# A change to a kernel

A Trainium2 kernel in Tile. Each change is traced through the code before it is run; then its result is given, and at the end why.

## The inputs

From the reference program:

~~~python
kernel_name = 'mk_seq_preln_d1_jaxref_r4_9ed6d1'
_drawn_inputs = setup_inputs
def setup_inputs(seed: int=0):
    np.random.seed(seed)
    _w = jnp.asarray
    def _L0_attn_setup():
        import jax, jax.numpy as jnp
        import numpy as np
        DIM = 256
        HEADS = 16
        DIM_HEAD = 64
        DIM_INNER = HEADS * DIM_HEAD
        def rms_norm(x, gamma):
            eps = 1e-12
            norm = jnp.maximum(jnp.linalg.norm(x, axis=-1, keepdims=True), eps)
            return x / norm * x.shape[-1] ** 0.5 * (gamma + 1.0)
        key = jax.random.key(seed)
        k1, k2, k3 = jax.random.split(key, 3)
        x = jax.random.normal(k1, (2, 512, DIM), dtype=jnp.float32)
        gamma = jnp.zeros((DIM,), dtype=jnp.float32)
        w_qkv = jax.random.normal(k2, (DIM, DIM_INNER * 3), dtype=jnp.float32) * DIM ** (-0.5)
        w_out = jax.random.normal(k3, (DIM_INNER, DIM), dtype=jnp.float32) * DIM_INNER ** (-0.5)
        return {'x': x, 'gamma': gamma, 'w_qkv': w_qkv, 'w_out': w_out}
    _L0_attn_in = _L0_attn_setup()
    def _L0_ffn_setup():
        import jax, jax.numpy as jnp
        import numpy as np
        NUM_EXPERTS = 8
        TOP_K = 2
        key = jax.random.key(seed)
        ks = jax.random.split(key, 4)
        B, S, H, F = (4, 1024, 256, 1024)
        x = jax.random.normal(ks[0], (B, S, H), dtype=jnp.float32)
        router_w = jax.random.normal(ks[1], (H, NUM_EXPERTS), dtype=jnp.float32) * 0.02
        w1 = jax.random.normal(ks[2], (H, F), dtype=jnp.float32) * 0.02
        b1 = jnp.zeros((F,), dtype=jnp.float32)
        w2 = jax.random.normal(ks[3], (F, H), dtype=jnp.float32) * 0.02
        b2 = jnp.zeros((H,), dtype=jnp.float32)
        return {'x': x, 'router_w': router_w, 'w1': w1, 'b1': b1, 'w2': w2, 'b2': b2}
    _L0_ffn_in = _L0_ffn_setup()
    _d = {'L0_attn_x': _L0_attn_in['x'], 'L0_attn_gamma': _L0_attn_in['gamma'], 'L0_attn_w_qkv': _L0_attn_in['w_qkv'], 'L0_attn_w_out': _L0_attn_in['w_out'], 'L0_ffn_router_w': _L0_ffn_in['router_w'], 'L0_ffn_w1': _L0_ffn_in['w1'], 'L0_ffn_b1': _L0_ffn_in['b1'], 'L0_ffn_w2': _L0_ffn_in['w2'], 'L0_ffn_b2': _L0_ffn_in['b2']}
    _x0 = _d['L0_attn_x']
    _d['L0_attn_x'] = jax.random.normal(jax.random.fold_in(jax.random.key(seed), 1), (8, 512, 256), dtype=_x0.dtype)
    del _x0
    return _d
def setup_inputs(seed=0):
    import zlib
    import numpy as np
    out = dict(_drawn_inputs(seed))
    spreads = {'L0_attn_gamma': (0.0, 0.416), 'L0_ffn_b1': (0.0, 0.1), 'L0_ffn_b2': (0.0, 0.1)}
    factors = {'L0_ffn_router_w': 8.0}
    for name, (base, spread) in spreads.items():
        noise = np.random.default_rng([zlib.crc32(name.encode()), seed]).standard_normal(out[name].shape)
        drawn = base * np.exp(spread * noise) if base else spread * noise
        out[name] = jnp.asarray(drawn.astype(out[name].dtype))
    for name, factor in factors.items():
        out[name] = (out[name] * factor).astype(out[name].dtype)
    return out
~~~

## The kernel

This version passes the check below. Parts that the changes do not touch are left out, as marked.

~~~python
from contextlib import ExitStack
from math import log
import concourse.bass as bass
import concourse.tile as tile
from concourse import mybir
from concourse.bass import ts
from concourse.masks import make_identity
from concourse._compat import with_exitstack
F32 = mybir.dt.float32
F32R = mybir.dt.float32r
F16 = mybir.dt.float16
U32 = mybir.dt.uint32
AF = mybir.ActivationFunctionType
ALU = mybir.AluOpType
AX = mybir.AxisListType
PSUM = bass.MemoryType.PSUM
DRAM = bass.MemoryType.DRAM
HEADS = 16
DH = 64
LN_EPS = 1e-5
NORM_EPS = 1e-12
P = 128
KEEP = False
# ... lines 24 to 40 stand in the diff
    def __init__(self, tc, engine, on=False):
        self.tc, self.engine, self.on, self.last = tc, engine, on, None
        self.behind = False
    def __getattr__(self, name):
        method = getattr(self.engine, name)
        def issue(*args, **kw):
            i = method(*args, **kw)
            if self.on or self.behind:
                if self.last is not None:
                    self.tc.add_manual_dep(
                        i.ins, self.last.name,
# ... lines 52 to 82 left out
):
    nc = Core(tc)
    nc.keep_order(True)
    B, S, D = x.shape
    INNER = HEADS * DH
    NE = router_w.shape[1]
    NF = w1.shape[1] // P
    NT = S // P
    NC = D // P
    NP = HEADS // 2
    NTA = B * NT
    const = ctx.enter_context(tc.tile_pool(name="const", bufs=1))
    stat = ctx.enter_context(tc.tile_pool(name="stat", bufs=1))
    tiny = ctx.enter_context(tc.tile_pool(name="tiny", bufs=3))
    stage = ctx.enter_context(tc.tile_pool(name="stage", bufs=6))
    dram = ctx.enter_context(tc.tile_pool(name="dram", bufs=1, space=DRAM))
# ... lines 99 to 101 left out
    def load_x(b, queues=(nc.sync,)):
        xs[b] = const.tile([P, NT, D], F32, tag="x", name=f"x{b}", bufs=2)
        for i, q in enumerate(queues):
            rows = ts(i, NT // len(queues))
            q.dma_start(out=xs[b][:, rows, :], in_=xr[b][:, rows, :])
    def staged(name, src, eng, shape=(NC, 512)):
        t = stage.tile([P, *shape], F32, tag="stage", name=name)
        eng.dma_start(out=t, in_=src)
        return t
    wqkv_r = w_qkv.rearrange("(c p) f -> p c f", p=P)
    load_x(0, (nc.sync, nc.scalar))
    gam = const.tile([P, NC], F32, name="gam")
    nc.sync.dma_start(out=gam, in_=gamma.rearrange("(c p) -> p c", p=P))
    raw = {}
    for name, off, eng in (
        ("q0", 0, nc.scalar), ("k0", INNER, nc.sync), ("v0", 2 * INNER, nc.sync),
        ("v1", 2 * INNER + 512, nc.sync), ("q1", 512, nc.sync), ("k1", INNER + 512, nc.sync),
    ):
        raw[name] = staged(f"w_{name}", wqkv_r[:, :, off : off + 512], eng)
    load_x(1)
    w_r = const.tile([P, NC, NE], F32, name="w_r")
    b_1 = const.tile([P, NF], F32, name="b_1")
    b_2 = const.tile([P, D], F32, name="b_2")
    def load_small():
        nc.sync.dma_start(out=w_r, in_=router_w.rearrange("(c p) e -> p c e", p=P))
        nc.sync.dma_start(out=b_1, in_=b1.rearrange("(c p) -> p c", p=P))
        nc.sync.dma_start(out=b_2, in_=b2.partition_broadcast(P))
    ident = const.tile([P, P], F32, name="ident")
    make_identity(tc.nc, ident)
    halves = const.tile([P, 2, NT], F32, name="halves")
    nc.vector.memset(halves[:, 0, :], -0.5)
    nc.vector.memset(halves[:, 1, :], 0.5)
    ones = const.tile([P, P], F32R, name="ones")
# ... lines 135 to 142 stand in the diff
    def split(hi, lo, src, eng):
        nc.scalar.copy(hi, src)
        return lambda: eng.tensor_tensor(lo, src, hi.bitcast(F32), ALU.subtract)
    def part_qk(n, half, c):
        hs, cs = slice(half * 8, half * 8 + 8), ts("qk".index(n), DH)
        src = raw[f"{n}{half}"].rearrange("p c (h e) -> p c h e", e=DH)[:, c]
        return wqk[0][:, c, hs, cs], wqk[1][:, c, hs, cs], src
    x2d = [dram.tile([P, NT, D], F32, tag=f"x2_{b}", name=f"x2_{b}") for b in range(B)]
    yTd = [dram.tile([P, NC, 2, S], F32, tag=f"yT_{b}", name=f"yT_{b}") for b in range(B)]
# ... lines 152 to 172 stand in the diff
        def square_wv(c, j):
            if j not in wsq:
                wsq[j] = stage.tile([P, NC, 512], F32R, tag="stage", name=f"wsq{j}")
            nc.scalar.activation(
                wsq[j][:, c, :], raw[f"v{j}"][:, c, :], AF.Square, scale=gam1[:, c : c + 1]
            )
        def sum_wv(j):
            pn = bank(f"pn{j}")
            for i in range(4):
                for c in range(NC):
                    nc.tensor.matmul(
                        pn[:, 2 * i : 2 * i + 2], wsq[j][:, c, ts(i, P)], ones[:, 0:2],
# ... lines 185 to 187 left out
        def find_scales(j, pn):
# ... lines 189 to 193 left out
            v.tensor_scalar(u, u, 3, None, ALU.add)
            v.tensor_scalar(u, u, 1, None, ALU.logical_shift_right)
            s = stat.tile([P, 4], U32, name=f"s_{j}")
            v.tensor_scalar(s, u, -1, 202, ALU.mult, ALU.add)
            si = stat.tile([P, 4], U32, name=f"si_{j}")
            v.tensor_scalar(si, u, 52, None, ALU.add)
# ... lines 200 to 203 left out
        def place_scales(j):
            diag[j] = stage.tile([P, 4, P], F32R, tag="stage", name=f"dg{j}")
            for i in range(4):
                nc.scalar.activation(
                    diag[j][:, i, :], ident, AF.Copy, scale=scales[j][0][:, i : i + 1]
                )
        def spread_scales(j):
            ps = bank(f"ps{j}")
            for i in range(4):
                nc.tensor.matmul(ps[:, ts(i, P)], ones, diag[j][:, i, :], start=True, stop=True)
            return None, lambda: [scale_wv(c, j, ps) for c in range(NC)]
        def scale_wv(c, j, ps):
            rv = raw[f"v{j}"][:, c, :]
            nc.vector.tensor_tensor(rv, rv, ps, ALU.mult)
        def split_wv(c, j, eng):
            cols = ts(j, 512)
            return split(wv[0][:, c, cols], wv[1][:, c, cols], raw[f"v{j}"][:, c, :], eng)
        raw_o = {}
        def load_wo(j):
            wo_r = w_out.rearrange("(c p) d -> p c d", p=P)
            raw_o[j] = staged(f"w_o{j}", wo_r[:, ts(j, 4), :], nc.sync, (4, D))
        def split_wo(k):
            t = raw_o[k // 4][:, k % 4, :]
            nc.vector.tensor_scalar(t, t, scales[k // 4][1][:, k % 4 : k % 4 + 1], None, ALU.mult)
            return split(wo[0][:, k, :], wo[1][:, k, :], t, nc.vector)
        def split_wr():
            hi, lo = wr[:, :, 0:NE], wr[:, :, NE : 2 * NE]
            return split(hi, lo, w_r, nc.vector)
        norm1, norm2 = {}, {}
        def new_norm(norm, b, tag):
            norm[b] = [tiny.tile([P, NT], F32, tag=f"{n}{tag}", name=n) for n in ("nm", "ssq")]
        def square(nm, ssq, xt, t):
            sq = e_p.tile([P, D], F32, tag="e", name="sq")
            c = slice(t, t + 1)
            nc.scalar.activation(sq, xt[:, t, :], AF.Square, bias=nm[:, c], accum_out=ssq[:, c])
        def sums1(b, ts_):
# ... lines 240 to 242 left out
            nc.vector.tensor_reduce(nm, xs[b][:, ts_, :], AX.X, ALU.add)
            nc.vector.tensor_scalar_mul(nm, nm, -1.0 / D)
        def scale1(b):
            ssq = norm1[b][1]
            t = tiny.tile([P, 2, NT], F32, tag="pow1", name="pow1")
            nc.vector.tensor_scalar(t[:, 0, :], ssq, 1.0 / D, LN_EPS, ALU.mult, ALU.add)
# ... lines 249 to 258 left out
        def scale1_product(b):
            norm, rstd = norm1[b][2:]
            nc.vector.scalar_tensor_tensor(norm, rstd, float(D) ** 0.5, norm, ALU.mult, ALU.mult)
        SCALE1 = (scale1, scale1_length, scale1_floor, scale1_invert, scale1_product)
        xn = {}
        def normalize(norm, b, t, tag):
            if t == 0:
                xn[tag, b] = work.tile([P, NT, D], F32, tag="xn", name=f"{tag}{b}")
            nm, _, sc = norm[b][:3]
            c = slice(t, t + 1)
            nc.vector.tensor_scalar(
                xn[tag, b][:, t, :], xs[b][:, t, :], nm[:, c], sc[:, c], ALU.add, ALU.mult
            )
        def transpose_x(b, c):
            if c == 0:
                xnT[b] = work.tile([P, NC, 2, S], F32R, tag="xnT", name=f"xnT{b}")
            pt = bank("pt")
            for t in range(NT):
                nc.tensor.transpose(pt[:, ts(t, P)], xn["x", b][:, t, ts(c, P)], ident)
            g = gam1[:, c : c + 1]
            hi, lo = xnT[b][:, c, 0, :], xnT[b][:, c, 1, :]
            return (
                lambda: nc.scalar.activation(hi, pt, AF.Copy, scale=g),
                lambda: nc.vector.scalar_tensor_tensor(
                    lo, pt, g, hi.bitcast(F32), ALU.mult, ALU.subtract
                ),
            )
        PARTS = ((0, 0), (1, 0), (0, 1))
        def make_v(b, t, j):
            pm = bank("pv")
            k = 0
            for c in range(NC):
                for i, m in PARTS:
                    nc.tensor.matmul(
                        pm, xnT[b][:, c, i, ts(t, P)], wv[m][:, c, ts(j, 512)],
# ... lines 294 to 300 stand in the diff
                lambda: nc.vector.tensor_tensor(
                    vt[:, :, DH + 2 : VW], src, vt[:, :, 0:DH], ALU.subtract
                ),
            )
        def qkv(g):
            b, h = divmod(g, HEADS)
            pm = bank("pqk")
            k = 0
            for c in range(NC):
                for i, m in PARTS:
                    nc.tensor.matmul(
                        pm, wqk[m][:, c, h, :], xnT[b][:, c, i, :],
                        start=(k == 0), stop=(k == 3 * NC - 1),
# ... lines 314 to 388 stand in the diff
                O[g // 2] = o_p.tile([P, NT, P], F32, tag="O", name=f"O{g // 2}")
            nc.vector.tensor_tensor(
                O[g // 2][:, :, ts(h % 2, DH)], po.pop(g)[:, :, 0:DH],
                rden.to_broadcast([P, NT, DH]), ALU.mult,
            )
        def transpose_o(p):
            pt = bank("pot")
            for t in range(NT):
                nc.tensor.transpose(pt[:, ts(t, P)], O[p][:, t, :], ident)
            O.pop(p)
            OT[p] = stage.tile([P, 2, S], F32R, tag="stage", name=f"OT{p}")
            hi, lo = OT[p][:, 0, :], OT[p][:, 1, :]
            return (
                lambda: nc.scalar.copy(hi, pt),
                lambda: nc.vector.tensor_tensor(lo, pt, hi.bitcast(F32), ALU.subtract),
            )
        def project(b, half, t):
            pm = bank("pp")
            k = 0
            for p in range(half * NP // 2, (half + 1) * NP // 2):
                o = OT[b * NP + p]
                for i, m in PARTS:
                    nc.tensor.matmul(
                        pm[:, :D], o[:, i, ts(t, P)], wo[m][:, p, :],
                        start=(k == 0), stop=(k == 3 * NP // 2 - 1),
                    )
                    k += 1
            xt = xs[b][:, t, :]
            if half == 0:
                return None, lambda: nc.vector.tensor_tensor(xt, pm[:, :D], xt, ALU.add)
            if t == 0:
                new_norm(norm2, b, 2)
            nm = norm2[b][0][:, t : t + 1]
            def add():
# ... lines 423 to 429 stand in the diff
            square(*norm1[b][:2], xs[b], t)
        def square2(b, t):
            square(*norm2[b][:2], xs[b], t)
        def scale2(b):
            t = tiny.tile([P, NT], F32, tag="pow2", name="pow2")
            nc.vector.tensor_scalar(t, norm2[b][1], 1.0 / D, LN_EPS, ALU.mult, ALU.add)
            nc.gpsimd.tensor_tensor(t, t, halves[:, 0, :], ALU.pow)
            norm2[b].append(t)
        yTs, lgT = {}, {}
        def transpose_y(b, c):
            py = bank("py")
            for t in range(NT):
                nc.tensor.transpose(py[:, ts(t, P)], xn["y", b][:, t, ts(c, P)], ident)
            yT = stage.tile([P, 2, S], F32R, tag="stage", name=f"yT{b}_{c}")
            yTs[b, c] = yT
# ... lines 445 to 454 stand in the diff
            for c in range(NC):
                yT = yTs.pop((b, c))
                nc.tensor.matmul(
                    pl[0 : 2 * NE, :], wr[:, c, :], yT[:, 0, :],
                    start=(c == 0), stop=False, skip_group_check=True,
                )
                nc.tensor.matmul(
                    pl[0:NE, :], wr[:, c, 0:NE], yT[:, 1, :],
                    start=False, stop=(c == NC - 1), skip_group_check=True,
                )
            lgT[b] = e_p.tile([2 * NE, S], F32, tag="e", name="lgT")
            return lambda: nc.scalar.copy(lgT[b], pl[0 : 2 * NE, :]), None
        def transpose_logits(b):
            pr = bank("pr")
            for t in range(NT):
                nc.tensor.transpose(
                    pr[:, ts(t, 2 * NE)], lgT[b][:, ts(t, P)], ident[0 : 2 * NE, 0 : 2 * NE]
                )
            lg = tiny.tile([P, NT, 2 * NE], F32, tag="lg", name="lg")
# ... lines 474 to 476 left out
        def route(b):
            prob = tiny.tile([P, NT, NE], F32, tag="prob", name="prob")
            one = tiny.tile([P, NT, 1], F32, tag="one", name="one")
            best = tiny.tile([P, NT, 8], F32, tag="best", name="best")
# ... lines 481 to 484 left out
            return [
                lambda: v.tensor_tensor(
                    prob, lgs[b][:, :, 0:NE], lgs[b][:, :, NE : 2 * NE], ALU.add
                ),
                lambda: v.tensor_reduce(one, prob, AX.X, ALU.max),
                lambda: v.tensor_tensor(prob, prob, ones8, ALU.subtract),
                lambda: nc.scalar.activation(prob, prob, AF.Exp),
                lambda: v.tensor_reduce(one, prob, AX.X, ALU.add),
                lambda: v.reciprocal(one, one),
                lambda: v.tensor_tensor(prob, prob, ones8, ALU.mult),
                lambda: [best_of(t) for t in range(NT)],
                lambda: v.tensor_reduce(one, tops, AX.X, ALU.add),
                lambda: v.reciprocal(one, one),
                lambda: v.tensor_tensor(tops, tops, one.to_broadcast([P, NT, 2]), ALU.mult),
                lambda: v.tensor_reduce(comb[:, b, :], tops, AX.X, ALU.add),
            ]
        def both(fn, *args):
# ... lines 502 to 515 stand in the diff
            square(*norm1[0], xs[0], t)
        nc.vector.tensor_scalar_add(gam1, gam, 1.0)
        scale1(0)
        lows = [split(*part_qk("q", 0, c), nc.vector) for c in range(NC)]
        lows += [split(*part_qk("k", 0, c), nc.gpsimd) for c in range(NC)]
        for low in lows:
            low()
        for fn in SCALE1[1:]:
            fn(0)
        for t in range(NT):
            normalize(norm1, 0, t, "x")
        for c in range(NC):
            square_wv(c, 0)
        parts = [transpose_x(0, c) for c in range(NC)]
        for high, _ in parts:
            high()
# ... lines 532 to 579 stand in the diff
        def at(slot, pos, fn, *args):
            units.setdefault((slot, pos), []).append((fn, args))
        bits = ([], [])
        def bit(row, slot, fn, *args):
            bits[row].append((slot, fn, args))
        held = []
        def take(s, n=1):
            last = held[:]
            held.clear()
            for row in bits:
                for _ in range(n):
                    if row and row[0][0] <= s:
                        _, fn, args = row.pop(0)
                        nc.vector.behind, nc.scalar.behind = BV, BA
                        rest = fn(*args)
                        nc.vector.behind = nc.scalar.behind = False
                        if rest:
                            held.append(rest)
            for rest in last:
                rest()
        routes = {}
        def route_step(b, k):
            if k == 0:
                routes[b] = route(b)
            routes[b][k]()
        NH = B * HEADS
# ... lines 606 to 618 stand in the diff
                for t, slot in enumerate(SECOND):
                    at(s0 + 16 + slot // 1, "ab"[slot % 1 > 0], project, b, 1, t)
                    bit(1, s0 + 16 + slot + 0.5, square2, b, t)
                n = s0 + 16.5 + SECOND[-1]
                bit(1, n, scale2, b)
# ... lines 624 to 630 stand in the diff
                at(s0 + 16 + YT + 3, "a", transpose_logits, b)
                for k in range(12):
                    bit(1, s0 + 16 + RT, route_step, b, k)
                for t in range(NT if b else 0):
                    bit(0, s0 + SUMS[t], sums1, b + 1, slice(t, t + 1))
                    bit(0, s0 + SUMS[t], square1, b + 1, t)
                for fn in SCALE1:
                    bit(0, s0 + (SC if b else L1), fn, b + 1)
# ... lines 639 to 645 stand in the diff
                parts = fn(*args)
                if parts:
                    later.append(parts)
            return later
        def finish(later):
            for parts in later:
# ... lines 652 to 658 stand in the diff
                ffn_w[n] = const.tile(shape, F32R, tag=f"big{n - 1}", name=f"w{n}s")
            if n == 1:
                if j == 0:
                    ffn_raw[n] = work.tile([P, 2, NC, 512], F32, tag="xnT", name="w_1")
                t = ffn_raw[n][:, j]
                src = w1.rearrange("(c p) f -> p c f", p=P)[:, :, ts(j, 512)]
            else:
                pool, tag = ((const, "x"), (work, "xn"))[j]
                bufs = {"bufs": 2} if j == 0 else {}
                t = pool.tile([P, NT, D], F32, tag=tag, name=f"w_2{j}", **bufs)
                src = w2.rearrange("(c p) d -> p c d", p=P)[:, ts(j, 4), :]
            nc.sync.dma_start(out=t, in_=src)
            ffn_raw[n, j] = t
        def split_w(n, j, i, eng):
            w, t = ffn_w[n], ffn_raw[n, j]
            if n == 1:
                return split(w[:, 0, i, ts(j, 512)], w[:, 1, i, ts(j, 512)], t[:, i, :], eng)
            else:
                r, q = slice(4 * j + 2 * i, 4 * j + 2 * i + 2), slice(2 * i, 2 * i + 2)
                return split(w[:, 0, r, :], w[:, 1, r, :], t[:, q, :], eng)
        def both_w(*args):
            split_w(*args)()
        def load_y(b):
            yT[b] = []
            if b % 2:
                both_c = work.tile([P, NC, 2, S], F32R, tag="xnT", name=f"y_{b}")
            for c in range(NC):
                if b % 2:
                    t = both_c[:, c]
                else:
                    t = stage.tile([P, 2, S], F32R, tag="stage", name=f"y_{b}_{c}")
# ... lines 690 to 710 stand in the diff
                    nc.tensor.matmul(
                        ph, ffn_w[1][:, m, c, ts(f, P)], yT[b][c][:, i, :],
                        start=(k == 0), stop=(k == 3 * NC - 1),
                    )
                    k += 1
            h = e_p.tile([P, S], F32, tag="e", name="h")
            hi, lo = hs[b, f]
            def gelu():
                for dst in (h, hi):
                    nc.scalar.activation(dst, ph, AF.Gelu_apprx_tanh, bias=b_1[:, f : f + 1])
# ... lines 721 to 727 stand in the diff
                for i, m in PARTS:
                    nc.tensor.matmul(
                        pf[:, :D], hs[b, f][i][:, ts(t, P)], ffn_w[2][:, m, f, :],
                        start=(k == 0), stop=(k == 3 * NF - 1),
                    )
                    k += 1
            r = res[b][:, t, :]
            nc.vector.tensor_tensor(r, pf[:, :D], b_2, ALU.add)
            nc.vector.scalar_tensor_tensor(
                r, r, comb[:, b, t : t + 1], x2[b][:, t, :], ALU.mult, ALU.add
            )
            nc.sync.dma_start(out=outr[b][:, t, :], in_=r)
        for j in range(2):
            at(NH - 4, "d", load_w, 1, j)
            at(NH - 4, "d", load_w, 2, j)
        for n in (1, 2):
            for j in range(2):
                for i in range(2):
                    if n == 1:
                        bit(1, NH - 2 + j * 0.5, split_w, n, j, i, nc.vector)
        at(NH - 1, "d", load_y, 0)
        for c in range(NC):
            bit(0, 0, split, *part_qk("q", 1, c), nc.vector)
            bit(0, 0, split, *part_qk("k", 1, c), nc.gpsimd)
        bit(0, 4, split_wr)
        at(S1, "b", sum_wv, 1)
        bit(1, S1 + 1.1, place_scales, 1)
        at(S1 + 1, "b", spread_scales, 1)
        for c in range(NC):
            bit(1, S1 + 2.1, split_wv, c, 1, (nc.vector, nc.gpsimd)[c])
        for j in range(2):
            at(LW + LV * j, "d", load_wo, j)
        at(3, "d", load_small)
        for k in range(NP):
# ... lines 762 to 830 stand in the diff
        take(NH + 9)
        b = B - 1
        tail = []
        for t in range(NT):
            tail += [(both_w, 2, t // 2, t % 2, nc.vector), (both, project, b, 1, t)]
        tail += [(square2, b, t) for t in range(NT)] + [(scale2, b), None, None]
        tail += [(normalize, norm2, b, t, "y") for t in range(NT)] + [None, None]
        for c in range(NC):
            tail += [(both, transpose_y, b, c), None]
        tail += [(both, router_logits, b), None, None, (both, transpose_logits, b), None]
# ... lines 841 to 843 left out
        both(transpose_o, NH // 2 - 1)
        finish([first_rows])
        def step(fn, *args):
            fn(*args)
            if tail:
                item = tail.pop(0)
# ... lines 850 to 868 left out
def kernel(**inputs):
# ... lines 870 to 884 left out
    for i, (shape, dtype) in enumerate(_OUTS):
        dt = _mybir.dt.from_np(_np.dtype(dtype))
        args.append(nc.dram_tensor(f"out_{i}_dram", shape, dt, kind="ExternalOutput").ap())
# ... lines 888 to 890 left out
    got = tuple(r.results[0][f"out_{i}_dram"] for i in range(len(_OUTS)))
    return got[0]
~~~

## The check

Each version is built for the chip and then run in the instruction-level simulator with its race detector on. The run must end, and the outputs must be finite and agree with the reference within bounds. A version can fail by a data race, a semaphore race, a deadlock, NaN or inf, wrong values, a read of memory that it has not written, or a refusal by the build. The simulator fills memory that was never written with NaN and refuses most reads of bytes that still belong to an earlier tile. Tile gives a tile its slot at its first write; tiles of one tag take their slots in the order in which the code first writes them, while other ready work may be reordered; a deadlock over slots is found when the kernel is built.

## Change 1, to the kernel above

~~~diff
--- before.py
+++ after.py
@@ -24,17 +24,32 @@
 PIN = 127
 FREE = 3
 V1 = 4
+SPLIT = 1
+CP = 3
+CQ = lambda nc: nc.sync
+PVD = 2
+EB, SB, TB = 4, 2, 2
+PW = (3, 3, 3, 3)
+X = PVD - 2
+PIPE = 0
+OQ = lambda nc: nc.gpsimd
+LQ = lambda nc: nc.gpsimd
+TT = (0, 1)
+CPY = (1, 3)
 WARM = 40
-KEEPS = (False, False, False, False)
+KEEPS = (False,) * 4
 BV, BA = False, False
-FIRST, LAST_FIRST, SECOND = (9.5, 10.5, 11.5, 12), (12.5, 13.5, 14, 14.5), (2, 3.5, 4, 5.5)
-V_LOW, V_HIGH = (-2.5, -1.5, -1, 0), (1.5, 6, 7, 8)
-YT = 7
-SUMS, SC, NX, RT = (8, 8.5, 9, 9.5), 10, 11, 11.5
+FIRST, LAST_FIRST, SECOND = (10.5, 11.5, 12.5, 13), (13.5, 14.5, 15, 15.5), (3, 4.5, 5, 6.5)
+V_LOW, V_HIGH = (-1.5, -0.5, 0, 1), (2.5, 7, 8, 9)
+V_FIRST = (0, 0.5, 1.5, 2)
+YT = 8 + X
+SUMS, SC, NX, RT = (9, 9.5, 10, 10.5), 11, 12, 12.5 + X
+FIRST, LAST_FIRST, SECOND = ([v + X for v in r] for r in (FIRST, LAST_FIRST, SECOND))
+TX = 13
 L1 = 5
 S1 = 0
-LX, LW, LV, LB, F2 = 6, 4, 1, 22, 5
-RING = 4
+LX, LW, LV, LB, F2 = 6, 4, 1, 23 + X, 5
+RING = 3
 SHIFT = 10
 VW = 130
 class Ordered:
@@ -135,8 +150,6 @@
     nc.vector.memset(ones.bitcast(F32), 1.0)
     gam1 = const.tile([P, NC], F32, name="gam1")
     first = const.tile([P, 1], F32, name="first")
-    cold = const.tile([P, 256], F16, name="cold")
-    nc.gpsimd.memset(cold, 0.0)
     nc.scalar.activation(first, ones[:, 0:1].bitcast(F32), AF.Exp)
     wqk = [const.tile([P, NC, HEADS, P], F32R, tag=f"big{i}", name=f"wqk{i}") for i in range(2)]
     wr = const.tile([P, NC, 2 * NE], F32R, name="wr")
@@ -152,21 +165,19 @@
     comb = stat.tile([P, B, NT], F32, name="comb")
     with ExitStack() as att:
         work = att.enter_context(tc.tile_pool(name="work", bufs=1))
-        e_p = att.enter_context(tc.tile_pool(name="e", bufs=4))
+        e_p = att.enter_context(tc.tile_pool(name="e", bufs=EB))
         hl_p = att.enter_context(tc.tile_pool(name="hl", bufs=2))
         o_p = att.enter_context(tc.tile_pool(name="o", bufs=2))
-        ps_a = att.enter_context(tc.tile_pool(name="ps_a", bufs=2, space=PSUM))
-        ps_s = att.enter_context(tc.tile_pool(name="ps_s", bufs=2, space=PSUM))
+        ps_s = att.enter_context(tc.tile_pool(name="ps_s", bufs=4, space=PSUM))
         ps_o = att.enter_context(tc.tile_pool(name="ps_o", bufs=1, space=PSUM))
         ps_m = att.enter_context(tc.tile_pool(name="ps_m", bufs=3, space=PSUM))
         def ring(name):
             return [work.tile([P, S], F32R, tag=f"{name}{r}", name=f"{name}{r}") for r in range(RING)]
-        KK, QQ, K1, QL = ring("KK"), ring("QQ"), ring("K1"), ring("QL")
-        VT = [work.tile([P, HEADS, VW], F16, tag=f"VT{r}", name=f"VT{r}") for r in range(2 * NT)]
+        QH, QL, KK = ring("QH"), ring("QL"), ring("KK")
+        VT = [work.tile([P, HEADS, VW], F16, tag=f"VT{r}", name=f"VT{r}") for r in range(NT)]
         wv = [work.tile([P, NC, INNER], F32R, tag=f"wv{i}", name=f"wv{i}") for i in range(2)]
         wo = [work.tile([P, NP, D], F32R, tag=f"wo{i}", name=f"wo{i}") for i in range(2)]
-        MX = [work.tile([P, 32], F32, tag=f"MX{r}", name=f"MX{r}") for r in range(3)]
-        xnT, O, OT, po, hl = {}, {}, {}, {}, {}
+        xnT, O, OT, po, hl, hT = {}, {}, {}, {}, {}, {}
         def bank(name):
             return ps_m.tile([P, S], F32, tag="pm", name=name)
         scales, wsq = {}, {}
@@ -294,7 +305,7 @@
                         start=(k == 0), stop=(k == 3 * NC - 1),
                     )
                     k += 1
-            vt = VT[(b % 2) * NT + t][:, 8 * j : 8 * j + 8, :]
+            vt = VT[t][:, 8 * j : 8 * j + 8, :]
             src = pm.rearrange("p (h e) -> p h e", e=DH)
             return (
                 lambda: nc.scalar.copy(vt[:, :, 0:DH], src),
@@ -314,75 +325,71 @@
                     )
                     k += 1
             r = g % RING
-            kk, qq, k1, ql = KK[r], QQ[r], K1[r], QL[r]
+            qh, ql, kk = QH[r], QL[r], KK[r]
             def copy(dst, src):
-                nc.sync.dma_start(out=dst.bitcast(F32), in_=src.bitcast(F32))
+                CQ(nc).dma_start(out=dst.bitcast(F32), in_=src.bitcast(F32))
             def high():
-                nc.scalar.copy(kk, pm)
-                copy(qq[0:DH, :], kk[0:DH, :])
-                copy(qq[DH:P, :], kk[0:DH, :])
-                copy(k1[0:DH, :], kk[DH:P, :])
+                nc.scalar.copy(qh, pm)
             def low():
-                nc.vector.tensor_tensor(ql, pm, kk.bitcast(F32), ALU.subtract)
-                copy(kk[0:DH, :], ql[DH:P, :])
-            return high, low
-        def find_max(g, t):
-            r = g % RING
-            pa = ps_a.tile([P, S], F32, tag="pa", name="pa")
-            if g < 2:
-                q, k = QQ[r][0:DH], K1[r][0:DH, :]
-            else:
-                q, k = QQ[r], KK[r]
-            nc.tensor.matmul(pa, q[:, ts(t, P)], k, start=True, stop=True)
-            mx = MX[g % len(MX)]
-            return lambda: nc.vector.tensor_reduce(
-                mx[:, t : t + 1], pa, AX.X, ALU.max, negate=True
-            )
-        def place_max(g):
-            mt = tiny.tile([32, P], F32, tag="mt", name=f"mt{g}")
-            for i in range(4):
-                nc.vector.transpose(mt[:, ts(i, 32)], MX[g % len(MX)][ts(i, 32), :])
-            nc.vector.tensor_scalar_add(mt[0:NT, :], mt[0:NT, :], SHIFT * log(2.0) * DH**0.5)
-            dst = QL[g % RING][DH : DH + 1, :].bitcast(F32)
-            nc.sync.dma_start(out=dst.rearrange("o (t q) -> o t q", t=NT), in_=mt[0:NT, :])
-        def scores(g, c):
+                for dst, half in ((ql[0:DH], slice(0, DH)), (kk[DH:P], slice(DH, P))):
+                    nc.vector.tensor_tensor(dst, pm[half], qh[half].bitcast(F32), ALU.subtract)
+            def place(i):
+                if i == 0:
+                    copy(kk[0:DH, :], qh[DH:P, :])
+                else:
+                    copy(qh[DH:P, :], qh[0:DH, :])
+            return high, low, place
+        def scores(g, t):
             r = g % RING
             ps = ps_s.tile([P, S], F32, tag="ps", name="ps")
-            nc.tensor.matmul(ps, KK[r][:, ts(c, P)], QQ[r], start=True, stop=False)
-            nc.tensor.matmul(
-                ps, K1[r][0 : DH + 1, ts(c, P)], QL[r][0 : DH + 1, :], start=False, stop=True
+            for i, q in enumerate((QH[r], QL[r])):
+                nc.tensor.matmul(ps, q[:, ts(t, P)], KK[r], start=(i == 0), stop=(i == 1))
+            if t == 0:
+                hl[g] = [
+                    hl_p.tile([P, NT, S], F16, tag=f"e{i}", name=f"e{i}_{g}", bufs=SB) for i in range(2)
+                ]
+            hi, lo = hl[g][0][:, t, :], hl[g][1][:, t, :]
+            e = e_p.tile([P, S], F32, tag="e", name="e")
+            mx = tiny.tile([P, 1], F32, tag="mx", name="mx", bufs=6)
+            def top():
+                nc.vector.tensor_reduce(mx, ps, AX.X, ALU.max, negate=True)
+                nc.vector.tensor_scalar(mx, mx, DH**-0.5, SHIFT * log(2.0), ALU.mult, ALU.add)
+            def exp():
+                nc.scalar.activation(e, ps, AF.Exp, bias=mx, scale=DH**-0.5)
+            def high():
+                nc.scalar.copy(hi, e)
+            def low(eng):
+                eng.tensor_tensor(lo, e, hi, ALU.subtract)
+            return top, exp, high, low
+        def turn(g, i, n, k):
+            if g not in hT:
+                hT[g] = [
+                    hl_p.tile([P, NT, NT, P], F16, tag=f"t{i}", name=f"t{i}_{g}", bufs=TB) for i in range(2)
+                ]
+            rows = ts(k, NT // n)
+            nc.sync.dma_start(
+                out=hT[g][i][:, rows].rearrange("p t c q -> p (t c) q"),
+                in_=hl[g][i][:, rows].rearrange("p t s -> p (t s)"),
+                transpose=True,
             )
-            if c == 0:
-                hl[g] = [
-                    hl_p.tile([P, NT, S], F16, tag=f"e{i}", name=f"e{i}_{g}") for i in range(2)
-                ]
-            hi, lo = hl[g][0][:, c, :], hl[g][1][:, c, :]
-            e = e_p.tile([P, S], F32, tag="e", name="e")
-            def exp():
-                nc.scalar.activation(e, ps, AF.Exp, scale=DH**-0.5)
-                nc.scalar.activation(hi, ps, AF.Exp, scale=DH**-0.5)
-            return exp, lambda eng: eng.tensor_tensor(lo, e, hi, ALU.subtract)
         def weigh(g, c):
             b, h = divmod(g, HEADS)
             if c == 0:
-                tt = e_p.tile([P, NT, P], F16, tag="e", name=f"tt{g}")
-                nc.sync.dma_start(out=tt, in_=hl[g][0][:, 0, :], transpose=True)
-            if c == 0:
                 po[g] = ps_o.tile([P, NT, P], F32, tag="po", name=f"po{g}")
-            hi, lo = hl[g]
-            v = VT[(b % 2) * NT + c][:, h, :]
+            hi, lo = hT[g]
+            v = VT[c][:, h, :]
             for t in range(NT):
                 last = c == NT - 1 and t == NT - 1
                 for a, w, n in ((hi, v[:, 0 : DH + 1], DH + 1), (hi, v[:, DH + 2 : VW], DH),
                                 (lo, v[:, 0 : DH + 1], DH + 1)):
                     nc.tensor.matmul(
-                        po[g][:, t, 0:n], a[:, c, ts(t, P)], w,
+                        po[g][:, t, 0:n], a[:, t, c, :], w,
                         start=(c == 0 and t == 0 and a is hi and n == DH + 1),
                         stop=(last and a is lo), skip_group_check=True,
                     )
         def divide(g):
             h = g % HEADS
-            hl.pop(g)
+            hl.pop(g), hT.pop(g)
             rden = tiny.tile([P, NT, 1], F32, tag="rden", name="rden")
             nc.vector.reciprocal(rden, po[g][:, :, DH : DH + 1])
             if h % 2 == 0:
@@ -423,7 +430,7 @@
                 nc.vector.scalar_tensor_tensor(
                     xt, pm[:, :D], 1.0, xt, ALU.mult, ALU.add, accum_out=nm
                 )
-                nc.sync.dma_start(out=x2d[b][:, t, :], in_=xt)
+                OQ(nc).dma_start(out=x2d[b][:, t, :], in_=xt)
                 nc.vector.tensor_scalar_mul(nm, nm, -1.0 / D)
             return None, add
         def square1(b, t):
@@ -445,10 +452,10 @@
             hi, lo = yT[:, 0, :], yT[:, 1, :]
             def high():
                 nc.scalar.copy(hi, py)
-                nc.sync.dma_start(out=yTd[b][:, c, 0], in_=hi.bitcast(F32))
+                OQ(nc).dma_start(out=yTd[b][:, c, 0], in_=hi.bitcast(F32))
             def low():
                 nc.vector.tensor_tensor(lo, py, hi.bitcast(F32), ALU.subtract)
-                nc.sync.dma_start(out=yTd[b][:, c, 1], in_=lo.bitcast(F32))
+                OQ(nc).dma_start(out=yTd[b][:, c, 1], in_=lo.bitcast(F32))
             return high, low
         def router_logits(b):
             pl = bank("pl")
@@ -502,14 +509,14 @@
             for part in fn(*args):
                 if part is not None:
                     part()
+        cold = e_p.tile([P, 256], F16, tag="e", name="cold")
+        nc.gpsimd.memset(cold, 0.0)
         warm = bank("warm")
         for i in range(WARM):
             nc.tensor.matmul(warm[:, 0:256], cold[:, 0:P], cold, start=True, stop=True)
-        for r in range(len(MX)):
-            nc.gpsimd.memset(MX[r], 0.0)
         for r in range(RING):
-            nc.gpsimd.memset(K1[r][DH : DH + 1, :].bitcast(F32), 1.0)
-        for r in range(2 * NT):
+            nc.gpsimd.memset(QL[r][DH:P, :].bitcast(F32), 0.0)
+        for r in range(NT):
             nc.gpsimd.memset(VT[r][:, :, DH : DH + 2], 1.0)
         for t in range(NT):
             sums1(0, slice(t, t + 1))
@@ -532,48 +539,27 @@
         for _, low in parts:
             low()
         _, scales0 = sum_wv(0)
-        high0, low0 = qkv(0)
+        high0, low0, place0 = qkv(0)
         scales0()
         for t in range(NT):
             sums1(1, slice(t, t + 1))
-        high1, low1 = qkv(1)
+        high1, low1, place1 = qkv(1)
         high0()
+        low0()
+        place0(0)
+        place0(1)
         place_scales(0)
-        low0()
         _, scale0 = spread_scales(0)
         high1()
+        low1()
+        place1(0)
+        place1(1)
         for t in range(NT):
             square1(1, t)
-        high2, low2 = qkv(2)
-        low1()
         scale0()
         lows = [split_wv(c, 0, (nc.vector, nc.gpsimd)[c]) for c in range(NC)]
         for low in lows:
             low()
-        maxes = [find_max(0, t) for t in range(2)]
-        v0 = make_v(0, 0, 0)
-        high2()
-        maxes[0]()
-        maxes[1]()
-        maxes = [find_max(0, t) for t in range(2, NT)]
-        v1 = make_v(0, 1, 0)
-        v0[0]()
-        maxes[0]()
-        maxes[1]()
-        place_max(0)
-        low2()
-        v0[1]()
-        max0 = find_max(1, 0)
-        v2 = make_v(0, 2, 0)
-        v1[0]()
-        max0()
-        v1[1]()
-        max1 = find_max(1, 1)
-        v3 = make_v(0, 3, 0)
-        v2[0]()
-        max1()
-        v2[1]()
-        max3 = find_max(1, 2)
         for c in range(NC):
             square_wv(c, 1)
         units = {}
@@ -606,13 +592,12 @@
         for b in range(B):
             s0 = b * HEADS
             for p in range(NP - (b == B - 1)):
-                at(s0 + 2 * p + 3, "a", transpose_o, b * NP + p)
+                at(s0 + 2 * p + 4 + X, "a", transpose_o, b * NP + p)
             for t, slot in enumerate(FIRST if b < B - 1 else LAST_FIRST):
                 at(s0 + slot // 1, "ab"[slot % 1 > 0], project, b, 0, t)
             for t in range(NT):
-                if b > 0:
-                    slot = V_LOW[t]
-                    at(s0 + slot // 1, "ab"[slot % 1 > 0], make_v, b, t, 0)
+                slot = V_LOW[t] if b else V_FIRST[t]
+                at(s0 + slot // 1, "ab"[slot % 1 > 0], make_v, b, t, 0)
                 slot = V_HIGH[t] if b else V1 + t + 0.5
                 at(s0 + slot // 1, "ab"[slot % 1 > 0], make_v, b, t, 1)
             if b + 1 < B:
@@ -624,7 +609,7 @@
                 for t in range(NT):
                     bit(1, n, normalize, norm2, b, t, "y")
                 if b + 2 < B:
-                    at(s0 + LB, "d", load_x, b + 2)
+                    at(s0 + LB, "d", load_x, b + 2, (LQ(nc),))
                 for c in range(NC):
                     at(s0 + 16 + YT + c, "ba"[c], transpose_y, b, c)
                 at(s0 + 16 + YT + 1, "b", router_logits, b)
@@ -639,7 +624,7 @@
                 for t in range(NT):
                     bit(0, s0 + (NX if b else L1), normalize, norm1, b + 1, t, "x")
                 for c in range(NC):
-                    at(s0 + 12, "ab"[c], transpose_x, b + 1, c)
+                    at(s0 + TX, "ab"[c], transpose_x, b + 1, c)
         def run(slot, pos):
             later = []
             for fn, args in units.pop((slot, pos), []):
@@ -652,7 +637,7 @@
                 for part in parts:
                     if part is not None:
                         part()
-        yT, x2, hs, res, ffn_w, ffn_raw = {}, {}, {}, {}, {}, {}
+        yT, x2, hs, res, ffn_w, ffn_raw, wide = {}, {}, {}, {}, {}, {}, {}
         def load_w(n, j):
             if n not in ffn_w:
                 shape = [P, 2, NC, NF * P] if n == 1 else [P, 2, NF, D]
@@ -690,21 +675,30 @@
                 nc.sync.dma_start(out=t.bitcast(F32), in_=yTd[b][:, c])
                 yT[b].append(t)
         def load_x2(b):
-            x2[b] = hl_p.tile([P, NT, D], F32, tag="e0", name=f"x2s_{b}")
+            x2[b] = hl_p.tile([P, NT, D], F32, tag="e0", name=f"x2s_{b}", bufs=SB)
             nc.sync.dma_start(out=x2[b], in_=x2d[b])
         def expand(b, f):
-            if f < NT:
-                t = work.tile([P, 2, S], F32R, tag=f"VT{b % 2 * NT + f}", name=f"h{b}_{f}")
+            if f < NT and b % 2:
+                if f % 2 == 0:
+                    wide[b, f // 2] = work.tile(
+                        [P, 2, 2, S], F32R, tag=f"wv{f // 2}", name=f"h{b}_{f}"
+                    )
+                t = wide[b, f // 2][:, f % 2]
+                hs[b, f] = t[:, 0, :], t[:, 1, :]
+            elif f < NT:
+                t = work.tile([P, 2, S], F32R, tag=f"VT{f}", name=f"h{b}_{f}")
                 hs[b, f] = t[:, 0, :], t[:, 1, :]
             else:
-                hs[b, f] = tuple(
-                    work.tile([P, S], F32R, tag=f"{n}{f - NT}", name=f"{n}{b}_{f}")
-                    for n in (("KK", "QQ"), ("K1", "QL"))[b % 2]
-                )
-            if f % 2 == 0:
-                ph = ps_s.tile([P, S], F32, tag="ps", name="ph")
-            else:
-                ph = ps_a.tile([P, S], F32, tag="pa", name="ph")
+                t = f - NT
+                if b % 2:
+                    both_h = hl_p.tile([P, 2, S], F32R, tag=f"t{t % 2}", name=f"h{b}_{f}", bufs=TB)
+                    hs[b, f] = both_h[:, 0, :], both_h[:, 1, :]
+                else:
+                    tags = (f"QH{t}", f"QL{t}") if t < RING else ("KK0", "KK1")
+                    hs[b, f] = tuple(
+                        work.tile([P, S], F32R, tag=n, name=f"{n}_{b}_{f}") for n in tags
+                    )
+            ph = ps_s.tile([P, S], F32, tag="ps", name="ph")
             k = 0
             for c in range(NC):
                 for i, m in PARTS:
@@ -721,7 +715,7 @@
             return gelu, lambda: nc.vector.tensor_tensor(lo, h, hi.bitcast(F32), ALU.subtract)
         def contract(b, t):
             if t == 0:
-                res[b] = hl_p.tile([P, NT, D], F32, tag="e1", name=f"res{b}")
+                res[b] = hl_p.tile([P, NT, D], F32, tag="e1", name=f"res{b}", bufs=SB)
             pf = bank("pf")
             k = 0
             for f in range(NF):
@@ -762,69 +756,86 @@
             bit(0, F2, split_wo, k)
         for row in bits:
             row.sort(key=lambda item: item[0])
-        before = [v3]
-        for s in range(NH + 1):
+        tiles, later, before, place_qk = {}, [], [], None
+        def begin(n):
+            if n < NT * NH:
+                tiles[n] = scores(*divmod(n, NT))
+        def top(n):
+            if n in tiles:
+                tiles[n][0]()
+        def end0(n):
+            if n in tiles:
+                tiles[n][1]()
+        def end1(n):
+            if n in tiles:
+                _, _, high, low = tiles.pop(n)
+                high()
+                low(nc.vector if n >= NT * NH - 2 else nc.gpsimd)
+        def pv(s, p):
+            if s >= PVD:
+                for c in range(NT):
+                    if PW[c] == p:
+                        weigh(s - PVD, c)
+                if p == PW[3]:
+                    divide(s - PVD)
+        for s in range(NH + PVD):
             if s == FREE:
                 nc.vector.on, nc.scalar.on, nc.gpsimd.on, nc.sync.on = KEEPS
             if s == PIN:
                 nc.keep_order(True)
-            live = 0 <= s < NH
-            ahead = 0 <= s + 2 < NH
-            if live:
-                exp0, low0 = scores(s, 0)
-                exp1, low1 = scores(s, 1)
-            if max3:
-                max3()
+            n = NT * s
+            more = s + 2 < NH
+            def turns(p):
+                if 0 < s <= NH:
+                    for i in range(2):
+                        if TT[i] == p:
+                            turn(s - 1, i, 1, 0)
+            def copies(p):
+                if more:
+                    for i in range(2):
+                        if CPY[i] == p:
+                            place_qk(i)
+            begin(n)
+            top(n)
+            end0(n - 1)
             finish(before)
-            if live:
-                exp0()
-            if s + 1 < NH:
-                max0 = find_max(s + 1, 3)
-            more = 1 < s + 3 < NH
+            end1(n - 1)
             if more:
-                high_qk, low_qk = qkv(s + 3)
-            if s + 1 < NH:
-                max0()
-                place_max(s + 1)
+                high_qk, low_qk, place_qk = qkv(s + 2)
+            turns(0)
+            pv(s, 0)
             take(s + 0.0)
-            if live:
-                exp1()
-            if live:
-                low0(nc.gpsimd)
-                low1(nc.vector if s == NH - 1 else nc.gpsimd)
-                exp2, low2 = scores(s, 2)
-            take(s + 0.2)
-            later = run(s, "a")
-            if ahead:
-                max1 = find_max(s + 2, 0)
+            begin(n + 1)
+            top(n + 1)
+            end0(n)
             if more:
                 high_qk()
-            if ahead:
-                max1()
-            if more:
                 low_qk()
-            if live:
-                exp2()
-                low2(nc.gpsimd)
-                exp3, low3 = scores(s, 3)
+            end1(n)
+            copies(1)
+            turns(1)
+            later = run(s, "a")
+            pv(s, 1)
+            take(s + 0.2)
+            begin(n + 2)
+            top(n + 2)
+            end0(n + 1)
             finish(later)
-            if ahead:
-                max2 = find_max(s + 2, 1)
-            if 0 <= s - 1 < NH:
-                for c in range(NT):
-                    weigh(s - 1, c)
-            if live:
-                exp3()
-                low3(nc.vector if s == NH - 1 else nc.gpsimd)
-            if ahead:
-                max2()
+            end1(n + 1)
+            copies(2)
+            turns(2)
+            pv(s, 2)
             take(s + 0.5)
+            begin(n + 3)
+            top(n + 3)
+            end0(n + 2)
+            end1(n + 2)
+            copies(3)
+            turns(3)
+            before = run(s, "b")
+            pv(s, 3)
+            run(s, "d")
             take(s + 0.5)
-            run(s, "d")
-            before = run(s, "b")
-            if 0 <= s - 1 < NH:
-                divide(s - 1)
-            max3 = find_max(s + 2, 2) if ahead else None
             take(s + 0.7)
         finish(before)
         take(NH + 9, 99)
~~~

### Trace

1. The diff, in order.
   - Constants: `RING = 3`, `PVD = 2`, `SB = TB = 2`, and slot tables moved one later.
   - `cold` moves from `const` to tag "e".
   - Pools: `ps_a` goes and `ps_s` gets 4 banks. Rings become QH, QL, KK. VT drops from 8 tiles to 4. MX goes.
   - `qkv` returns `high, low, place`. `scores` puts queries on partitions and takes a row max into `mx`. `turn` adds DMA transposes into tags t0/t1. `weigh` reads `hT`.
   - DRAM stores of x2 and yT, and later x loads, go to the gpsimd queue.
   - Setup: QL rows 64..127 are zeroed, and the prologue is shorter.
   - The unit table, `expand`'s tags and the main loop (130 slots) change.

2. Space. PSUM is 4 (`ps`) + 1 (`po`, [4,128] fp32 = 2048 bytes) + 3 (`pm`) = 8 banks, which fits. SBUF: rings go from 16 to 9 tiles of 2 KiB and VT loses 4 x 4160 bytes. The new t0/t1 add 2 x 2 x 4096 = 16 KiB. The net is a fall.

3. Are the score operands right? `pm` rows 0..63 hold q and rows 64..127 hold k.
   - After `high`, `qh` = [q_hi; k_hi]. `low` writes `ql[0:DH]` = q_lo and `kk[DH:P]` = k_lo, each with inputs on its own partitions and only one from PSUM.
   - `place(0)` copies `qh[DH:P]` to `kk[0:DH]`; `place(1)` then copies q_hi over `qh[DH:P]`.
   - Result: QH = [q_hi; q_hi], KK = [k_hi; k_lo], QL = [q_lo; 0]. Two matmuls give hi.hi + hi.lo + lo.hi. The zeros come from `memset(QL[r][DH:P, :]...)`, and no attention line writes those rows again.

4. Can `place(1)` destroy k_hi before its readers finish? The Trainium skill's DMA page says two DMAs on one queue are not ordered in completion. Here `place(0)` reads `qh[DH:P]` and `place(1)` writes it, both as tile accesses, as does `low`. Tile records the write-after-read on the same bytes and inserts the semaphore wait, and code order is `low_qk()`, `copies(1)`, `copies(3)`. Closed.

5. Ring of three. At slot s, `qkv(s + 2)` rewrites entry (s+2)%3 = (s-1)%3. Head s-1's last scores, `begin(n + 3)`, were issued in slot s-1. At s=0: heads 0 and 1 come from the prologue, head 2 goes in entry 2. At s=125: head 127 goes in entry 1, last read by head 124 in slot 124. Head s+2 has both copies issued by slot s. Closed.

6. Softmax. `ps` is [query, key], and `negate=True` gives -max. The next op makes -max/8 + 10 ln 2 per partition, the bias of Exp with scale 1/8. The peak is 1024, inside fp16. `mx` is written in `top` before `exp`. Tile -1 at s=0 is absent from `tiles`; tile 511 ends in slot 128 through `end0(n - 1)` and `end1(n - 1)`.

7. Transposes. Input is [128, 2048] of 2-byte data, output [128, 16, 128] in SBUF, from sync only. Block t*4+c becomes [key, query], and `a[:, t, c, :]` as stationary against `VT[c]` gives [query, value]. All of `hl[s-1]` is written before `turns(0)` in slot s. The size and queue fit the page's constraints, and one stream is used.

8. Are two buffers enough? `hl[s]` is first written in slot s while `hl[s-1]` is being turned; `hl[s-2]` had its last read in slot s-1. `hT[s-1]` is written in slot s while `hT[s-2]` is weighed at p=3; `hT[s-3]` was weighed in slot s-1. The late `hl.pop` is no matter, since release depends on accessors. Two each suffice.

9. Does single VT lose values of the earlier batch? Batch b-1 weighs heads 8..15 in relative slots -6..1. `V_LOW` writes only heads 0..7, in -2b, -1b, 0a, 1a; head 0 is weighed at slot 2, p=3. `V_HIGH` writes heads 8..15 in 2b, 7a, 8a, 9a; old head 15 was weighed in slot 1 and new head 8 is weighed in slot 10. Batch 0: `V_FIRST` ends with 2a, finished before `pv(2, 3)`, and the high halves come in 4b..7b. Every write stands on the right side.

10. Could banks deadlock, with evacuations after a later `top`? Units per position are at most two: 0a has `transpose_o` and `make_v`, 8a the same, 9a `make_v` and `transpose_y`, 13a `project` and `transpose_x`, 13b of the last batch `project` and of the others `transpose_x`, 0b of batch 0 `sum_wv` and `make_v`, 1b of batch 0 `spread_scales` and `make_v`. The `qkv` bank is drained before run "a". Three banks hold this.

11. Producers at new slots. `divide(2p+1)` falls in slot 2p+3, `transpose_o` in 2p+4. `FIRST` begins at 10b after pair 3 in 10a; `SECOND` begins at 19a after pair 7 in 18a. `xnT[b]` is last read by head 15's `qkv` in slot 13 and rewritten from 13a; its second part finishes at slot 14 before `qkv`. Row 0 runs sums 9..10, five scale steps in 11 and four normalizes in 12, then `transpose_x` in 13. Row 1 has six items at 23, the last in `take(24.0)`, before `transpose_y` at 24b.

12. Stage tag, 6 slots. At slot 22: pairs 4..7 and the next 0, 1 make six; 22b releases four. In the last batch pairs 0..3 go at 15b, then OT4, OT5, two y tiles, OT6 and OT7 make six. Tight but enough.

13. Do queued loads wait on something behind them? `load_x` on gpsimd at slot 23 needs the remaining normalizes, the last in `take(24.0)`. The vector reaches them through `top(n)`, whose `ps` slot was freed by an older exp. No gpsimd result issued after the load is needed. `load_w(1, 0)` at slot 124 takes tag xnT while head 127's `qkv` is issued in slot 125. That matmul needs KK/QH only through PE program order, from copies issued before the load, and a bank whose evacuation was issued before the load. No cycle either way.

14. FFN tags. Even b: VT0..3 (4096 in 4160 bytes), QH/QL 0..2, KK0/KK1. Odd b: wv0/wv1, 8 KiB each for two h tiles, and t0/t1 with two buffers, four tiles. Neighbouring batches share none, and all attention readers precede. `cold` is memset before the warm matmuls. Tail lines that drive `expand` are left out.

15. Forecast: no fault was followed to a failure. The riskiest new access is the single-buffered VT rewritten across batches; `V_HIGH` starting at 2.5 against head 15's `weigh` in slot 1 closes it. What remains open is the builder's view of the wide transpose and the omitted tail. A pass is expected.

Verdict before the run: it passes the check (chance of passing: 83 in 100).

### Result

The version passed the check.

## Why change 1 passed

A near version read memory that it had not written, or went out of bounds:

~~~text
RuntimeError: Attempt to read data for sbuf tensor xnT1_1971 (id: 260) accessed memory that's potentially conflicting with
  - xnT0_255 (line 283, id: 54)
~~~

From that version to this one (the hunks that bear on the fault; 9 others are left out):

~~~diff
--- before.py
+++ after.py
@@ -783,22 +791,28 @@
                         if TT[i] == p:
                             turn(s - 1, i, 1, 0)
+            def copies(p):
+                if more:
+                    for i in range(2):
+                        if CPY[i] == p:
+                            place_qk(i)
             begin(n)
             top(n)
-            end(n - 1)
+            end0(n - 1)
+            finish(before)
+            end1(n - 1)
             if more:
                 high_qk, low_qk, place_qk = qkv(s + 2)
             turns(0)
-            finish(before)
             pv(s, 0)
             take(s + 0.0)
             begin(n + 1)
             top(n + 1)
-            end(n)
+            end0(n)
             if more:
                 high_qk()
                 low_qk()
+            end1(n)
+            copies(1)
             turns(1)
-            if more:
-                place_qk()
             later = run(s, "a")
             pv(s, 1)
~~~

Tag "xnT" has one buffer. `transpose_x(1, 0)` runs at 13a and `transpose_x(1, 1)` at 13b. The writes of the second chunk are not in that call: `run(s, "b")` hands them to `before`, and only `finish(before)` in slot 14 issues them. In the same slot `qkv(s + 2)` is head 16, the first head of batch 1, which reads both chunks of `xnT1`. The passing loop has `finish(before)` and then `qkv(s + 2)`.

The near version had `finish(before)` after `turns(0)`, so after that `qkv`. Chunk 0 was already written by `finish(later)` in slot 13, and the tile had taken its slot. Chunk 1 still held the bytes of `xnT0`. The message names exactly this pair: a read of `xnT1_1971` conflicting with `xnT0_255`. That head 16's matmul is the reader follows from the code; the message does not print the instruction. The deciding rule is the code's own: deferred writes must be issued before the read, because Tile derives dependencies from accesses in the order written. The message's rule refuses bytes of an earlier tile.

The printed hunk also splits `end` into `end0` and `end1` and moves the `place_qk` copies; neither writes this tile. The 9 other hunks are not printed, so their lines cannot be checked here. Moving `finish(before)` alone was not run.

The trace in hindsight. The forecast was right. Step 11 decided it: the "second part finishes at slot 14 before `qkv`", with head 15's `qkv` in slot 13 and `transpose_x` from 13a. Recounted, that holds. Step 15 named VT as the riskiest access, while the near run broke on the `xnT` order that step 11 closed in half a sentence. The result settles for the build and simulator the doubts left open in step 15, the wide transpose and the omitted tail; the chip was not run. Step 14 rested partly on tail lines left out.

To carry over. When a software pipeline returns deferred writes and their calls or slots are moved, find for each single-buffered tile the first read of every chunk and check that the deferred write is issued earlier in code, here at the batch change in slot 14.
